# Deeper expert-weight ring and a wider, two-queue final combine in the mixture-of-experts tail

A Trainium2 kernel in raw Bass, reviewed for correctness before it was run.

## The reference

~~~python
import numpy as np
import jax
import jax.numpy as jnp
def _softmax(x, axis=-1):
    return jax.nn.softmax(x, axis=axis)
def _gelu(x):
    return jax.nn.gelu(x, approximate=True)
def _silu(x):
    return jax.nn.silu(x)
def _sigmoid(x):
    return jax.nn.sigmoid(x)
def _layernorm(x, axis=-1, eps=1e-05):
    m = jnp.mean(x, axis=axis, keepdims=True)
    v = jnp.var(x, axis=axis, keepdims=True)
    return (x - m) / jnp.sqrt(v + eps)
def _scatter_add(tgt, idx, src, axis=0):
    return tgt.at[idx].add(src)
def _segment_sum(src, seg, n):
    return jax.ops.segment_sum(src, seg, n)
kernel_name = 'mk_adaln_d1_jaxref_r8_97f226'
def setup_inputs(seed: int=0):
    np.random.seed(seed)
    _w = jnp.asarray
    def _L0_attn_setup():
        import jax, jax.numpy as jnp
        import numpy as np
        LR = 0.001
        def _mlp(params, h):
            W1, b1, W2, b2 = params
            return jax.nn.silu(h @ W1 + b1) @ W2 + b2
        key = jax.random.key(seed)
        ks = jax.random.split(key, 6)
        B, S, D = (8, 256, 128)
        sc = 1.0 / np.sqrt(D)
        x = jax.random.normal(ks[0], (B, S, D), dtype=jnp.float32)
        W_Q = jax.random.normal(ks[1], (D, D), dtype=jnp.float32) * sc
        W_KV = jax.random.normal(ks[2], (D, 2 * D), dtype=jnp.float32) * sc
        W1 = jax.random.normal(ks[3], (D, D), dtype=jnp.float32) * sc
        b1 = jnp.zeros((D,), dtype=jnp.float32)
        W2 = jax.random.normal(ks[4], (D, D), dtype=jnp.float32) * sc
        b2 = jnp.zeros((D,), dtype=jnp.float32)
        return {'x': x, 'W_Q': W_Q, 'W_KV': W_KV, 'W1': W1, 'b1': b1, 'W2': W2, 'b2': b2}
    _L0_attn_in = _L0_attn_setup()
    def _L0_ffn_setup():
        import jax, jax.numpy as jnp
        import numpy as np
        import math
        D_MODEL, D_FF, N_EXPERTS, TOP_K, N_SHARED = (128, 512, 8, 2, 1)
        B, T = (4, 128)
        SCALE = 1.0 / math.sqrt(N_SHARED + TOP_K / N_EXPERTS)
        key = jax.random.key(seed)
        ks = jax.random.split(key, 10)
        s1 = 1.0 / math.sqrt(D_MODEL)
        s2 = 1.0 / math.sqrt(D_FF)
        return {'x': jax.random.normal(ks[0], (B, T, D_MODEL), dtype=jnp.float32), 'w_router': jax.random.normal(ks[1], (N_EXPERTS, D_MODEL), dtype=jnp.float32) * s1, 'W1': jax.random.normal(ks[2], (N_EXPERTS, D_FF, D_MODEL), dtype=jnp.float32) * s1, 'b1': jax.random.normal(ks[3], (N_EXPERTS, D_FF), dtype=jnp.float32) * 0.02, 'W2': jax.random.normal(ks[4], (N_EXPERTS, D_MODEL, D_FF), dtype=jnp.float32) * s2, 'b2': jax.random.normal(ks[5], (N_EXPERTS, D_MODEL), dtype=jnp.float32) * 0.02, 'Ws1': jax.random.normal(ks[6], (D_FF, D_MODEL), dtype=jnp.float32) * s1, 'bs1': jax.random.normal(ks[7], (D_FF,), dtype=jnp.float32) * 0.02, 'Ws2': jax.random.normal(ks[8], (D_MODEL, D_FF), dtype=jnp.float32) * s2, 'bs2': jax.random.normal(ks[9], (D_MODEL,), dtype=jnp.float32) * 0.02}
    _L0_ffn_in = _L0_ffn_setup()
    _L0_c = _w((lambda *s: np.random.randn(*s).astype(np.float32) * 0.05)(4, 128))
    _L0_wmod = _w((lambda *s: np.random.randn(*s).astype(np.float32) * 0.05)(128, 6 * 128) * 128 ** (-0.5))
    _d = {'L0_attn_x': _L0_attn_in['x'], 'L0_attn_W_Q': _L0_attn_in['W_Q'], 'L0_attn_W_KV': _L0_attn_in['W_KV'], 'L0_attn_W1': _L0_attn_in['W1'], 'L0_attn_b1': _L0_attn_in['b1'], 'L0_attn_W2': _L0_attn_in['W2'], 'L0_attn_b2': _L0_attn_in['b2'], 'L0_ffn_w_router': _L0_ffn_in['w_router'], 'L0_ffn_W1': _L0_ffn_in['W1'], 'L0_ffn_b1': _L0_ffn_in['b1'], 'L0_ffn_W2': _L0_ffn_in['W2'], 'L0_ffn_b2': _L0_ffn_in['b2'], 'L0_ffn_Ws1': _L0_ffn_in['Ws1'], 'L0_ffn_bs1': _L0_ffn_in['bs1'], 'L0_ffn_Ws2': _L0_ffn_in['Ws2'], 'L0_ffn_bs2': _L0_ffn_in['bs2'], 'L0_c': _L0_c, 'L0_wmod': _L0_wmod}
    _x0 = _d['L0_attn_x']
    _d['L0_attn_x'] = jax.random.normal(jax.random.fold_in(jax.random.key(seed), 1), (4, 1024, 128), dtype=_x0.dtype)
    del _x0
    return _d
def reference(L0_attn_x, L0_attn_W_Q, L0_attn_W_KV, L0_attn_W1, L0_attn_b1, L0_attn_W2, L0_attn_b2, L0_ffn_w_router, L0_ffn_W1, L0_ffn_b1, L0_ffn_W2, L0_ffn_b2, L0_ffn_Ws1, L0_ffn_bs1, L0_ffn_Ws2, L0_ffn_bs2, L0_c, L0_wmod):
    def _L0_attn_ref(x, W_Q, W_KV, W1, b1, W2, b2):
        import jax, jax.numpy as jnp
        import numpy as np
        LR = 0.001
        def _mlp(params, h):
            W1, b1, W2, b2 = params
            return jax.nn.silu(h @ W1 + b1) @ W2 + b2
        kv = x @ W_KV
        k, v = jnp.split(kv, 2, axis=-1)
        k = jnp.swapaxes(k, 0, 1)
        v = jnp.swapaxes(v, 0, 1)
        def loss_fn(params, k_t, v_t):
            return jnp.mean((_mlp(params, k_t) - v_t) ** 2)
        def step(params, kvt):
            k_t, v_t = kvt
            g = jax.grad(loss_fn)(params, k_t, v_t)
            new_params = tuple((p - LR * gp for p, gp in zip(params, g)))
            return (new_params, None)
        params, _ = jax.lax.scan(step, (W1, b1, W2, b2), (k, v))
        q = x @ W_Q
        return _mlp(params, q)
    def _L0_ffn_ref(x, w_router, W1, b1, W2, b2, Ws1, bs1, Ws2, bs2):
        import jax, jax.numpy as jnp
        import numpy as np
        import math
        D_MODEL, D_FF, N_EXPERTS, TOP_K, N_SHARED = (128, 512, 8, 2, 1)
        B, T = (4, 128)
        SCALE = 1.0 / math.sqrt(N_SHARED + TOP_K / N_EXPERTS)
        logits = jnp.einsum('btd,ed->bte', x, w_router)
        probs = jax.nn.softmax(logits, axis=-1)
        vals, idx = jax.lax.top_k(probs, TOP_K)
        gates = jnp.sum(jax.nn.one_hot(idx, N_EXPERTS, dtype=x.dtype) * vals[..., None], axis=-2)
        hs = jax.nn.gelu(jnp.einsum('btd,fd->btf', x, Ws1) + bs1)
        acc = jnp.einsum('btf,df->btd', hs, Ws2) + bs2
        h = jax.nn.gelu(jnp.einsum('btd,efd->btef', x, W1) + b1)
        y = jnp.einsum('btef,edf->bted', h, W2) + b2
        acc = acc + jnp.einsum('bted,bte->btd', y, gates)
        return SCALE * acc
    x = L0_attn_x
    mod = (_silu(L0_c) @ L0_wmod).reshape(L0_c.shape[0], 6, 1, -1)
    sa, ca, ga, sb, cb, gb = (mod[:, 0], mod[:, 1], mod[:, 2], mod[:, 3], mod[:, 4], mod[:, 5])
    ga = (2 * (ga >= 0) - 1) * jnp.maximum(jnp.abs(ga), 0.25)
    gb = (2 * (gb >= 0) - 1) * jnp.maximum(jnp.abs(gb), 0.25)
    h = _layernorm(x, axis=-1) * (1 + ca) + sa
    x = x + ga * _L0_attn_ref(h, L0_attn_W_Q, L0_attn_W_KV, L0_attn_W1, L0_attn_b1, L0_attn_W2, L0_attn_b2)
    h = _layernorm(x, axis=-1) * (1 + cb) + sb
    x = x + gb * _L0_ffn_ref(h, L0_ffn_w_router, L0_ffn_W1, L0_ffn_b1, L0_ffn_W2, L0_ffn_b2, L0_ffn_Ws1, L0_ffn_bs1, L0_ffn_Ws2, L0_ffn_bs2)
    return x
_drawn_inputs = setup_inputs
def setup_inputs(seed=0):
    import zlib
    import numpy as np
    out = dict(_drawn_inputs(seed))
    spreads = {'L0_attn_b1': (0.0, 0.558), 'L0_attn_b2': (0.0, 0.332)}
    factors = {'L0_attn_W_KV': 8.0,
     'L0_ffn_b1': 42.401,
     'L0_ffn_b2': 28.111,
     'L0_ffn_bs1': 8.0,
     'L0_ffn_bs2': 8.0}
    for name, (base, spread) in spreads.items():
        noise = np.random.default_rng([zlib.crc32(name.encode()), seed]).standard_normal(out[name].shape)
        drawn = base * np.exp(spread * noise) if base else spread * noise
        out[name] = jnp.asarray(drawn.astype(out[name].dtype))
    for name, factor in factors.items():
        out[name] = (out[name] * factor).astype(out[name].dtype)
    return out
~~~

## The kernel before

This version passed the check below.

Parts that the change does not touch are left out, as marked.

~~~python
from contextlib import ExitStack
import concourse.bass as bass
from concourse import mybir
ACT = mybir.ActivationFunctionType
ALU = mybir.AluOpType
F32 = mybir.dt.float32
BF16 = mybir.dt.bfloat16
F32R = mybir.dt.float32r
I32 = mybir.dt.int32
AX_X = mybir.AxisListType.X
P = 128
B, S, D = 4, 1024, 128
STEPS = P // B
CH = S // STEPS
E, F = 8, 512
FT = F // P
GRP = 4
NG = CH // GRP
TOK = GRP * P
LR = 0.001
KAPPA = LR * 2.0 / (B * D)
SCALE = (1 + 2 / E) ** -0.5
EPS = 1e-5
N_H = 3
TOL = 2.0 ** -10
TS = 2 * P
SH = TS
SUB = TS // P
SLAB = 2 * F + FT + D
N_TILES = (2 * B * S) // TS + E - 1
CAP = B * S
N_SH = B * S // SH
XS_ROWS = -(-(E * CAP + (E - 1) * TS) // (8 * P)) * 8 * P
RX = 4
YS_ROWS = 2 * B * S + RX * TS
ROW = D + 4
N_TAB = E + E + E * E + CAP // TS + N_TILES + CH + 8
def program(nc, x, w_q, w_kv, w1, b1, w2, b2, w_router,
            s_w1t, s_b1, s_w2t, s_b2, cond, w_mod, slabs, ident_in, before_in, lower_in, tabs_in, xs, ys, out):
    with ExitStack() as ctx:
        ctx.enter_context(nc.allow_non_contiguous_dma(reason="small transposed operands"))
        def sb(name, shape, dt=F32):
            return ctx.enter_context(nc.sbuf_tensor(name, shape, dt))
        scan_sems, spent = ExitStack(), []
        def sem(name):
            return ctx.enter_context(nc.semaphore(name))
        def scan_sem(name):
            spent.append(scan_sems.enter_context(nc.semaphore(name)))
            return spent[-1]
        bank = [ctx.enter_context(nc.psum_tensor(f"bank{i}", [P, 512], F32)) for i in range(8)]
# ... lines 51 to 89 left out
        slot_i = sb("slot_i", [P, CH, 2], I32)
        etab = sb("etab", [P, N_TILES])
        e_i = sb("e_i", [P, N_TILES], I32)
        row_i = sb("row_i", [P, N_TILES], I32)
        bs2T = sb("bs2T", [P, 1])
        sb1 = sb("sb1", [P, FT])
        cut = {}
        at = 0
        for name, width in (("iota", E), ("down", E), ("tri", E * E), ("step", CAP // TS), ("tile", N_TILES), ("tau", CH), ("dump", 8)):
            cut[name] = tabs[:, at:at + width]
            at += width
        sw = sb("sw", [P, 2, FT, P])
        w1H, w1L, w2H, w2L = (sb(n, [P, FT, P], F32R) for n in ("w1H", "w1L", "w2H", "w2L"))
        block = lambda: nc.Block()
        def phase(stack):
            return lambda name, shape, dt=F32: stack.enter_context(nc.sbuf_tensor(name, shape, dt))
        class LayerNorm:
# ... lines 107 to 142 left out
            def vector(self, dve):
                self.refine(dve)
                with dve.Fori(0, NG // 2) as pair:
                    g = pair * 2
                    for k in range(2):
                        dve.wait_ge(self.tr, g + k + 1)
                        for j in range(GRP):
                            c = (g + k) * GRP + j
                            dve.tensor_scalar(hstage[:, k, j, :], xr[:, c, :], mean[:, bass.ts(c, 1)], rstd[:, bass.ts(c, 1)],
                                              ALU.subtract, ALU.mult).then_inc(self.norm, 1)
            def transpose(self, pe, g, k):
# ... lines 154 to 158 left out
            def scalar(self, act):
# ... lines 160 to 163 left out
                act.wait_ge(modT_ready, 2)
                with act.Fori(0, NG // 2) as pair:
                    g = pair * 2
                    for k in range(2):
                        act.wait_ge(self.tr, g + k + 3)
                        src = bank[k][:, :].rearrange("p (c t) -> p c t", c=GRP)
                        for b in range(B):
                            rows = slice(b * STEPS, (b + 1) * STEPS)
                            cp = nc.scalar.activation(hT[:, bass.ts(g + k, GRP), rows], src[:, :, rows], ACT.Identity,
                                                      bias=modT[:, self.shift, b:b + 1], scale=modT[:, self.shift + 1, b:b + 1])
                        cp.then_inc(self.copied, 1)
        modT_ready = sem("modT_ready")
        with ExitStack() as stack, block() as blk:
# ... lines 177 to 205 left out
            def _(act):
# ... lines 207 to 214 left out
                act.wait_ge(sc_ready, 1)
                nc.scalar.copy(scB[:, :, :], scT[:, :].unsqueeze(2).broadcast_to([P, B, STEPS])).then_inc(sc_ready, 1)
                ln1.scalar(act)
                act.wait_ge(s_w, 32)
# ... lines 219 to 221 left out
            def _(pe):
# ... lines 223 to 233 left out
                pe.sem_inc(ln1.tr, 2)
                with pe.Fori(0, NG // 2) as pair:
                    for k in range(2):
                        ln1.transpose(pe, pair * 2, k)
# ... lines 238 to 282 left out
        RING = 4
        kv = [psb(f"kv{i}", [P, 2 * P]) for i in range(RING)]
        krow = [psb(f"krow{i}", [P, P]) for i in range(RING)]
        G = [psb(f"G{i}", [P, P]) for i in range(RING)]
# ... lines 287 to 299 left out
        HZ, HY, HF, HG, LA, LB, LC, LD = (bank[i] for i in range(8))
        LAb, LBb = bankb[4], bankb[5]
        with block() as blk:
# ... lines 303 to 564 left out
            def _(act):
# ... lines 566 to 571 left out
                def l_at(m, j):
                    if j == 0:
                        act.wait_ge(l_b1, 2 * m + 2)
                    act.wait_ge(l_z, 2 * m + j + 1)
                    nc.scalar.activation(aL[:, :], LA[:, 0:P], ACT.Silu, bias=b1L[:, 0:1]).then_inc(l_a, 1)
                    nc.scalar.activation(tL[:, :], LA[:, 0:P], ACT.Tanh, bias=b1hL[:, 0:1], scale=0.5).then_inc(l_t, 1)
                def l_arow_(m, j):
                    act.wait_ge(l_T, 2 * m + j + 1)
# ... lines 580 to 583 left out
                def h_at(c, i):
                    if i == 0:
                        act.wait_ge(h_b1, 2 * c + 2)
                    act.wait_ge(h_z, N_H * c + i + 1)
                    nc.scalar.activation(aH[:, :], HZ[:, 0:P], ACT.Silu, bias=b1c[:, 0:1]).then_inc(h_a, 1)
                    nc.scalar.activation(tH[:, :], HZ[:, 0:P], ACT.Tanh, bias=b1h[:, 0:1], scale=0.5).then_inc(h_t, 1)
                def h_arow_(c, i):
                    act.wait_ge(h_Ta, N_H * c + i + 1)
# ... lines 592 to 829 left out
        with block() as blk:
# ... lines 831 to 834 left out
            w_step = sem("w_step")
            def holding(eng):
                return eng.value_load(count[0:1, 0:1], min_val=0, max_val=4 * P)
            def steps(eng, body):
                with eng.Fori(0, CH) as c:
                    with eng.Fori(0, STEPS) as j:
# ... lines 841 to 874 left out
            def _(act):
                with act.If(holding(act) < 4 * P):
                    def step(c, j, n):
                        act.wait_ge(k_step, n + 1)
                        nc.scalar.copy(k4[:, :], bank[0][:, 0:2 * B]).then_inc(kc_step, 1)
                        act.wait_ge(z_step, n + 1)
                        nc.scalar.activation(a4[:, :], bank[1][:, 0:B], ACT.Silu, bias=b1c[:, 0:1]).then_inc(a_step, 1)
                        nc.scalar.activation(t4[:, :], bank[1][:, 0:B], ACT.Tanh, bias=b1h[:, 0:1],
                                             scale=0.5).then_inc(t_step, 1)
# ... lines 884 to 920 left out
        with ExitStack() as stack, block() as blk:
# ... lines 922 to 936 left out
            def _(pe):
# ... lines 938 to 959 left out
                hidden(NG - 1, 1)
                result(NG - 2, 0)
                result(NG - 1, 1)
            @blk.scalar
            def _(act):
# ... lines 965 to 968 left out
                act.sem_inc(o_ready, 2)
                with act.Fori(0, NG // 2) as pair:
                    g = pair * 2
                    for k in range(2):
                        act.wait_ge(qz_ready, g + k + 1)
                        act.wait_ge(o_ready, g + k + 1)
                        nc.scalar.activation(qa[k][:, :], bank[2 + k][:, :], ACT.Silu, bias=b1c[:, 0:1]).then_inc(qa_ready, 1)
            @blk.vector
            def _(dve):
# ... lines 978 to 981 left out
                def times_gate(g, k):
                    dve.wait_ge(o_ready, g + 3)
                    dve.wait_ge(x1_ready, g + 1)
                    dve.tensor_tensor(t1[k][:, :, :], bank[4 + k][:, :].rearrange("p (c d) -> p c d", c=GRP),
                                      gate[:, 0, :].unsqueeze(1).broadcast_to([P, GRP, D]), ALU.mult).then_inc(o_used, 1)
                def statistics(g):
                    dve.wait_ge(x1_ready, g + 3)
# ... lines 989 to 991 left out
                times_gate(0, 0)
                with dve.Fori(0, NG // 2 - 1) as pair:
                    g = pair * 2
                    times_gate(g + 1, 1)
                    statistics(g)
                    times_gate(g + 2, 0)
                    statistics(g + 1)
                times_gate(NG - 1, 1)
                statistics(NG - 2)
                statistics(NG - 1)
            @blk.gpsimd
            def _(pool):
                pool.sem_inc(x1_ready, 2)
                pool.wait_ge(gab_ready, 1)
                with pool.Fori(0, NG) as g:
                    xs = xr[:, bass.ts(g, GRP), :]
                    pool.tensor_tensor(xs, xs, gab[:, :].unsqueeze(1).broadcast_to([P, GRP, D]), ALU.add).then_inc(xg_ready, 1)
                pool.wait_ge(xg_ready, NG)
                with pool.Fori(0, NG // 2) as pair:
                    for k in range(2):
                        g = pair * 2 + k
                        pool.wait_ge(o_used, g + 3)
                        xs = xr[:, bass.ts(g, GRP), :]
                        pool.tensor_tensor(xs, t1[k][:, :, :], xs, ALU.add).then_inc(x1_ready, 1)
        scan_sems.close()
        tail = ExitStack()
        hrow = phase(tail)("hrow", [P, CH, ROW])
        with ExitStack() as stack, block() as blk:
# ... lines 1020 to 1025 left out
            tri = psb("tri", [P, E, E])
            past = psb("past", [P, N_TILES, E])
            first, rowf = psb("first", [P, N_TILES]), psb("rowf", [P, N_TILES])
            ln2 = LayerNorm("ln2", 2)
            centred, placed, turned, hT_ready = sem("centred"), sem("placed"), sem("turned"), sem("hT_ready")
# ... lines 1031 to 1033 left out
            def _(pe):
                def route(g):
# ... lines 1036 to 1039 left out
                    return mm
                for g in range(NG):
                    pe.wait_ge(placed, (g + 1) * GRP)
                    if g >= 2:
# ... lines 1044 to 1047 left out
                    if g:
                        route(g - 1)
                route(NG - 1).then_inc(lg_ready, 1)
                pe.wait_ge(sel_ready, 1)
                pe.matmul(bank[3][:, 0:CH * E], lowerb[:, :], selb[:, :, :].rearrange("p c e -> p (c e)"),
                          start=True, stop=False, skip_group_check=True)
                after = bank[3][:, 0:(CH + 1) * E].rearrange("p (c e) -> p c e", e=E)
                for c in range(CH):
                    mm = pe.matmul(after[:, c + 1:CH + 1, :], onesq[:, :],
                                   selb[:, c, :].unsqueeze(1).broadcast_to([P, CH - c, E]),
                                   start=False, stop=(c == CH - 1), skip_group_check=True)
                mm.then_inc(pos_ready, 1)
            @blk.scalar
            def _(act):
                act.wait_ge(ln2.var_ready, 1)
                nc.scalar.activation(tmp[:, :], var[:, :], ACT.Sqrt).then_inc(ln2.std_ready, 1)
                nc.scalar.preload_act_table_set("exp_and_others")
                for g in range(NG):
                    act.wait_ge(turned, g + 1)
                    nc.scalar.copy(hT[:, g * GRP:(g + 1) * GRP, :].rearrange("p c t -> p (c t)"),
# ... lines 1068 to 1075 left out
            def _(dve):
# ... lines 1077 to 1089 left out
                centre(0)
                for g in range(NG):
                    if g + 1 < NG:
                        centre(g + 1)
                    place(g)
                n = [0]
                def link(ins):
                    ins.then_inc(step, 1)
                    n[0] += 1
                    dve.wait_ge(step, n[0])
                bc = lambda t: t[:, :].unsqueeze(2).broadcast_to([P, CH, E])
                row = lambda name: cut[name].unsqueeze(1).broadcast_to([P, CH, E])
                dve.wait_ge(lg_copied, 1)
                link(dve.tensor_reduce(top1[:, :], lg[:, :, :], AX_X, ALU.max))
# ... lines 1104 to 1132 left out
                link(dve.tensor_copy(cnt[:, :], bank[3][:, CH * E:(CH + 1) * E]))
                link(dve.tensor_tensor(over[:, :, :], cnt[:, :].unsqueeze(2).broadcast_to([P, E, CAP // TS]),
                                       cut["step"].unsqueeze(1).broadcast_to([P, E, CAP // TS]), ALU.is_gt))
                link(dve.tensor_reduce(need[:, :], over[:, :, :], AX_X, ALU.add))
                link(dve.tensor_tensor(tri[:, :, :], need[:, :].unsqueeze(1).broadcast_to([P, E, E]),
                                       cut["tri"].rearrange("p (a b) -> p a b", b=E), ALU.mult))
                link(dve.tensor_reduce(last[:, :], tri[:, :, :], AX_X, ALU.add))
                link(dve.tensor_tensor(past[:, :, :], cut["tile"].unsqueeze(2).broadcast_to([P, N_TILES, E]),
                                       last[:, :].unsqueeze(1).broadcast_to([P, N_TILES, E]), ALU.is_ge))
                link(dve.tensor_reduce(etab[:, :], past[:, :, :], AX_X, ALU.add))
                link(dve.tensor_tensor(past[:, :, :], past[:, :, :], need[:, :].unsqueeze(1).broadcast_to([P, N_TILES, E]), ALU.mult))
                link(dve.tensor_reduce(first[:, :], past[:, :, :], AX_X, ALU.add))
                link(dve.tensor_tensor(rowf[:, :], cut["tile"], first[:, :], ALU.subtract))
                link(dve.tensor_scalar(rowf[:, :], rowf[:, :], float(TS), None, ALU.mult))
                link(dve.scalar_tensor_tensor(out=rowf[:, :], in0=etab[:, :], scalar=float(CAP), in1=rowf[:, :],
                                              op0=ALU.mult, op1=ALU.add))
                dve.tensor_copy(row_i[:, :], rowf[:, :])
                dve.tensor_scalar(e_i[:, :], etab[:, :], float(E - 1), None, ALU.min)
        HALF = FT // 2
        with block() as blk:
            psb = phase(tail)
            hgH, hgL = ([psb(f"{n}{i}", [P, SH], F32R) for i in range(2)] for n in ("hgH", "hgL"))
            hx = [psb(f"hx{i}", [P, HALF, SH]) for i in range(2)]
            hhH, hhL = ([psb(f"{n}{i}", [P, FT, SH], F32R) for i in range(2)] for n in ("hhH", "hhL"))
            yT = [psb(f"yT{i}", [P, SH]) for i in range(2)]
            ysh = psb("ysh", [P, SUB, D])
            xt = [psb(f"xt{i}", [P, SUB, ROW]) for i in range(RX)]
            slab = [psb(f"slab{i}", [P, SLAB]) for i in range(3)]
            hg = [psb(f"hg{i}", [P, TS]) for i in range(2)]
            hid = [psb(f"hid{i}", [P, FT, TS]) for i in range(2)]
            yb = [psb(f"yb{i}", [P, SUB, D]) for i in range(2)]
            yo = [psb(f"yo{i}", [P, SUB, D]) for i in range(RX)]
            row2 = psb("row2", [P, SUB])
            gt = [psb(f"gt{i}", [P, SUB]) for i in range(RX)]
            dst = [psb(f"dst{i}", [P, SUB], I32) for i in range(RX)]
            yg = [psb(f"yg{i}", [P, GRP, 2 * D]) for i in range(RX)]
            s_disp = sem("s_disp")
            s_xt, s_sc, s_yg = ([sem(f"{n}{i}") for i in range(RX)] for n in ("s_xt", "s_sc", "s_yg"))
            s_slab = [sem(f"s_slab{i}") for i in range(3)]
            hgH_ready, hgL_ready = sem("hgH_ready"), sem("hgL_ready")
            u_ready, x_ready, hi_ready, h_ready = sem("up_ready"), sem("gelu_ready"), sem("hi_ready"), sem("hid_ready")
            y_ready, yt_ready, ty_ready, post_ready = sem("down_ready"), sem("yt_ready"), sem("ty_ready"), sem("post_ready")
            sh_ready, meta_step, meta_ready = sem("sh_ready"), sem("meta_step"), sem("meta_ready")
            sum_ready, scaled_ready, fin_ready, s_out = sem("sum_ready"), sem("scaled_ready"), sem("fin_ready"), sem("s_out")
            e_tx, e_hg, e_u, e_x, e_y, e_yb, e_yo = (sem(f"e_{n}") for n in "tx hg u x y yb yo".split())
            out_v = [out[b].rearrange("(c t) d -> t c d", t=STEPS) for b in range(B)]
            ys_v = ys[0:2 * B * S, :].rearrange("(c p k) d -> p c (k d)", p=P, k=2)
            def store(sp, g):
                sp.wait_ge(fin_ready, g + 1)
                for b in range(B):
                    sp.dma_start(out_v[b][:, g * GRP:(g + 1) * GRP, :],
                                 xr[b * STEPS:(b + 1) * STEPS, g * GRP:(g + 1) * GRP, :]).then_inc(s_out, 16)
            def u_half(t, n):
                return bank[2 * (t % 2) + n // HALF][:, (n % HALF) * SH:(n % HALF + 1) * SH]
            def turned_half(t):
                return bank[6 + t % 2][:, 0:SH]
            def e_half(j, n):
                return bank[2 * (j % 2) + n // HALF][:, (n % HALF) * TS:(n % HALF + 1) * TS]
            def fed(j):
                return bank[6 + j % 2][:, 0:TS]
            @blk.sync
            def _(sp):
                def weights(j):
                    if j >= 3:
                        sp.wait_ge(e_yb, j - 2)
                    e = sp.value_load(e_i[0:1, j:j + 1], min_val=0, max_val=E - 1)
                    sp.dma_start(slab[j % 3][:, :], slabs[:, bass.ds(e, 1), :].rearrange("p o w -> p (o w)")).then_inc(s_slab[j % 3], 16)
                for j in range(3):
                    weights(j)
                sp.wait_ge(s_disp, 16 * 2 * CH)
                for j in range(N_TILES):
                    if j >= RX:
                        sp.wait_ge(e_tx, j - RX + 1)
                        sp.wait_ge(meta_ready, j - RX + 1)
                    row = sp.value_load(row_i[0:1, j:j + 1], min_val=0, max_val=XS_ROWS - TS)
                    sp.dma_start(xt[j % RX][:, :, :], xs[bass.ds(row, TS), :].rearrange("(s p) w -> p s w", p=P)).then_inc(s_xt[j % RX], 16)
                    if j >= RX:
                        weights(j - 1)
                weights(N_TILES - 1)
                for r in range(RX):
                    sp.wait_ge(s_sc[r], 16 * SUB * len(range(r, N_TILES, RX)))
                for g in range(NG):
                    if g >= RX:
                        sp.wait_ge(fin_ready, g - RX + 1)
                    sp.dma_start(yg[g % RX][:, :, :], ys_v[:, g * GRP:(g + 1) * GRP, :]).then_inc(s_yg[g % RX], 16)
                    if g >= RX - 1:
                        store(sp, g - RX + 1)
                for g in range(NG - RX + 1, NG):
                    store(sp, g)
                sp.wait_ge(s_out, 16 * B * NG)
            @blk.tensor
            def _(pe):
                def up(t):
                    pe.wait_ge(hgL_ready, t + 1)
                    if t >= 2:
                        pe.wait_ge(x_ready, FT * (t - 1))
                    for n in range(FT):
                        for m, (w, h) in enumerate(((w1H, hgH), (w1H, hgL), (w1L, hgH))):
                            mm = pe.matmul(u_half(t, n), w[:, n, :], h[t % 2][:, :], start=(m == 0), stop=(m == 2))
                        if n % HALF == HALF - 1:
                            mm.then_inc(u_ready, 1)
                def down(t):
                    if t >= 2:
                        pe.wait_ge(yt_ready, t - 1)
                    for n in range(FT):
                        pe.wait_ge(h_ready, 2 * t + n // HALF + 1)
                        for m, (w, h) in enumerate(((w2H, hhH), (w2H, hhL), (w2L, hhH))):
                            mm = pe.matmul(bank[4 + t % 2][:, 0:SH], w[:, n, :], h[t % 2][:, n, :],
                                           start=(n == 0 and m == 0), stop=(n == FT - 1 and m == 2))
                    mm.then_inc(y_ready, 1)
                def turn(t):
                    pe.wait_ge(yt_ready, t + 1)
                    if t >= 2:
                        pe.wait_ge(post_ready, t - 1)
                    for s in range(SUB):
                        tr = pe.transpose(turned_half(t)[:, s * P:(s + 1) * P], yT[t % 2][:, s * P:(s + 1) * P], ident[:, :])
                    tr.then_inc(ty_ready, 1)
                def feed(j):
                    pe.wait_ge(s_xt[j % RX], 16 * (j // RX + 1))
                    if j >= 2:
                        pe.wait_ge(e_hg, j - 1)
                    for s in range(SUB):
                        tr = pe.transpose(fed(j)[:, s * P:(s + 1) * P], xt[j % RX][:, s, 0:D], ident[:, :])
                    tr.then_inc(e_tx, 1)
                def e_up(j):
                    pe.wait_ge(s_slab[j % 3], 16 * (j // 3 + 1))
                    pe.wait_ge(e_hg, j + 1)
                    if j >= 2:
                        pe.wait_ge(e_x, FT * (j - 1))
                    for n in range(FT):
                        mm = pe.matmul(e_half(j, n), slab[j % 3][:, n * P:(n + 1) * P], hg[j % 2][:, :], start=True, stop=True)
                        if n % HALF == HALF - 1:
                            mm.then_inc(e_u, 1)
                def e_down(j):
                    if j >= 2:
                        pe.wait_ge(e_yb, j - 1)
                    for s in range(SUB):
                        for n in range(FT):
                            if s == 0:
                                pe.wait_ge(e_x, FT * j + n + 1)
                            mm = pe.matmul(bank[4 + j % 2][:, s * D:(s + 1) * D], hid[j % 2][:, n, s * P:(s + 1) * P],
                                           slab[j % 3][:, F + n * P:F + (n + 1) * P], start=(n == 0), stop=(n == FT - 1))
                    mm.then_inc(e_y, 1)
                up(0)
                for t in range(N_SH):
                    if t + 1 < N_SH:
                        up(t + 1)
                    if t:
                        turn(t - 1)
                    down(t)
                turn(N_SH - 1)
                pe.wait_ge(x_ready, FT * N_SH)
                pe.wait_ge(post_ready, N_SH)
                feed(0)
                feed(1)
                e_up(0)
                for j in range(N_TILES):
                    if j + 2 < N_TILES:
                        feed(j + 2)
                    if j + 1 < N_TILES:
                        e_up(j + 1)
                    e_down(j)
            @blk.scalar
            def _(act):
                def high(t):
                    if t >= 2:
                        act.wait_ge(u_ready, 2 * (t - 1))
                    src = hT[:, t * SUB:(t + 1) * SUB, :].rearrange("p c t -> p (c t)")
                    nc.scalar.copy(hgH[t % 2][:, :], src).then_inc(hgH_ready, 1)
                def gelu(t):
                    for n in range(FT):
                        a = n // HALF
                        act.wait_ge(u_ready, 2 * t + a + 1)
                        if t:
                            act.wait_ge(h_ready, 2 * (t - 1) + a + 1)
                        nc.scalar.activation(hx[a][:, n % HALF, :], u_half(t, n),
                                             ACT.Gelu_apprx_tanh, bias=sb1[:, n:n + 1]).then_inc(x_ready, 1)
                def evacuate(t):
                    act.wait_ge(y_ready, t + 1)
                    if t >= 2:
                        act.wait_ge(ty_ready, t - 1)
                    nc.scalar.activation(yT[t % 2][:, :], bank[4 + t % 2][:, 0:SH], ACT.Identity,
                                         bias=bs2T[:, 0:1]).then_inc(yt_ready, 1)
                def e_gelu(j):
                    if j >= 2:
                        act.wait_ge(e_y, j - 1)
                    for n in range(FT):
                        act.wait_ge(e_u, 2 * j + n // HALF + 1)
                        nc.scalar.activation(hid[j % 2][:, n, :], e_half(j, n), ACT.Gelu_apprx_tanh,
                                             bias=slab[j % 3][:, 2 * F + n:2 * F + n + 1]).then_inc(e_x, 1)
                nc.scalar.preload_act_table_set("gelu_apprx_tanh_and_others")
                high(0)
                high(1)
                gelu(0)
                for t in range(N_SH):
                    if t + 2 < N_SH:
                        high(t + 2)
                    if t + 1 < N_SH:
                        gelu(t + 1)
                    evacuate(t)
                for j in range(N_TILES):
                    e_gelu(j)
            @blk.vector
            def _(dve):
                def low(t):
                    dve.wait_ge(hgH_ready, t + 1)
                    src = hT[:, t * SUB:(t + 1) * SUB, :].rearrange("p c t -> p (c t)")
                    if t >= 2:
                        dve.wait_ge(u_ready, 2 * (t - 1))
                    dve.tensor_tensor(hgL[t % 2][:, :], src, hgH[t % 2][:, :].bitcast(F32), ALU.subtract).then_inc(hgL_ready, 1)
                def split(t):
                    if t >= 2:
                        dve.wait_ge(y_ready, t - 1)
                    for a in range(2):
                        dve.wait_ge(x_ready, FT * t + (a + 1) * HALF)
                        hi, lo = (h[t % 2][:, a * HALF:(a + 1) * HALF, :] for h in (hhH, hhL))
                        dve.tensor_copy(hi, hx[a][:, :, :]).then_inc(hi_ready, 1)
                        dve.wait_ge(hi_ready, 2 * t + a + 1)
                        dve.tensor_tensor(lo, hx[a][:, :, :], hi.bitcast(F32), ALU.subtract).then_inc(h_ready, 1)
                def post(t):
                    dve.wait_ge(ty_ready, t + 1)
                    dve.tensor_tensor(ysh[:, :, :], turned_half(t).rearrange("p (s d) -> p s d", s=SUB),
                                      gate[:, 1, :].unsqueeze(1).broadcast_to([P, SUB, D]), ALU.mult).then_inc(post_ready, 1)
                    dve.wait_ge(post_ready, t + 1)
                    xc = xr[:, t * SUB:(t + 1) * SUB, :]
                    dve.tensor_tensor(xc, ysh[:, :, :], xc, ALU.add).then_inc(sh_ready, 1)
                    dve.wait_ge(sh_ready, t + 1)
                def e_high(j):
                    dve.wait_ge(e_tx, j + 1)
                    if j >= 2:
                        dve.wait_ge(e_u, 2 * (j - 1))
                    dve.tensor_copy(hg[j % 2][:, :], fed(j)).then_inc(e_hg, 1)
                def meta(j):
                    r = j % RX
                    if j >= RX:
                        dve.wait_ge(s_sc[r], 16 * SUB * (j // RX))
                    e = etab[:, j:j + 1]
                    dve.scalar_tensor_tensor(out=row2[:, :], in0=xt[r][:, :, D + 1], scalar=e, in1=xt[r][:, :, D],
                                             op0=ALU.not_equal, op1=ALU.add)
                    dve.scalar_tensor_tensor(out=gt[r][:, :], in0=xt[r][:, :, D + 1], scalar=e, in1=xt[r][:, :, D + 3],
                                             op0=ALU.not_equal, op1=ALU.mult).then_inc(meta_step, 1)
                    dve.wait_ge(meta_step, j + 1)
                    dve.tensor_tensor(dst[r][:, :], row2[:, :], cut["dump"][:, SUB * r:SUB * (r + 1)], ALU.min)
                    dve.tensor_tensor(gt[r][:, :], xt[r][:, :, D + 2], gt[r][:, :], ALU.add).then_inc(meta_ready, 1)
                    dve.wait_ge(meta_ready, j + 1)
                def e_post(j):
                    r = j % RX
                    dve.wait_ge(e_y, j + 1)
                    dve.tensor_tensor(yb[j % 2][:, :, :], bank[4 + j % 2][:, 0:SUB * D].rearrange("p (s d) -> p s d", s=SUB),
                                      slab[j % 3][:, 2 * F + FT:SLAB].unsqueeze(1).broadcast_to([P, SUB, D]), ALU.add).then_inc(e_yb, 1)
                    dve.wait_ge(e_yb, j + 1)
                    dve.wait_ge(meta_ready, j + 1)
                    for s in range(SUB):
                        dve.tensor_scalar(yo[r][:, s, :], yb[j % 2][:, s, :], gt[r][:, s:s + 1], None, ALU.mult).then_inc(e_yo, 1)
                low(0)
                low(1)
                split(0)
                for t in range(N_SH):
                    if t + 2 < N_SH:
                        low(t + 2)
                    if t + 1 < N_SH:
                        split(t + 1)
                    if t:
                        post(t - 1)
                post(N_SH - 1)
                for j in range(2):
                    e_high(j)
                    meta(j)
                for j in range(N_TILES):
                    if j + 2 < N_TILES:
                        e_high(j + 2)
                        meta(j + 2)
                    e_post(j)
                for g in range(NG):
                    r = g % RX
                    dve.wait_ge(s_yg[r], 16 * (g // RX + 1))
                    dve.tensor_tensor(yg[r][:, :, 0:D], yg[r][:, :, 0:D], yg[r][:, :, D:2 * D], ALU.add).then_inc(sum_ready, 1)
                    dve.wait_ge(sum_ready, g + 1)
                    dve.tensor_tensor(yg[r][:, :, 0:D], yg[r][:, :, 0:D], gate[:, 1, :].unsqueeze(1).broadcast_to([P, GRP, D]),
                                      ALU.mult).then_inc(scaled_ready, 1)
            @blk.gpsimd
            def _(pool):
                for c in range(CH):
                    for k in range(2):
                        pool.indirect_dma_start(out=xs[:, :], out_offset=bass.IndirectOffsetOnAxis(ap=slot_i[:, c, k:k + 1], axis=0),
                                                in_=hrow[:, c, :], in_offset=None).then_inc(s_disp, 16)
                def scatter(j):
                    r = j % RX
                    pool.wait_ge(meta_ready, j + 1)
                    for s in range(SUB):
                        pool.wait_ge(e_yo, SUB * j + s + 1)
                        pool.indirect_dma_start(out=ys[:, :], out_offset=bass.IndirectOffsetOnAxis(ap=dst[r][:, s:s + 1], axis=0),
                                                in_=yo[r][:, s, :], in_offset=None).then_inc(s_sc[r], 16)
                for j in range(N_TILES):
                    scatter(j)
                pool.wait_ge(sh_ready, N_SH)
                for g in range(NG):
                    pool.wait_ge(scaled_ready, g + 1)
                    xc = xr[:, g * GRP:(g + 1) * GRP, :]
                    pool.tensor_tensor(xc, yg[g % RX][:, :, 0:D], xc, ALU.add).then_inc(fin_ready, 1)
        tail.close()
_INS = ['L0_attn_x', 'L0_attn_W_Q', 'L0_attn_W_KV', 'L0_attn_W1', 'L0_attn_b1', 'L0_attn_W2', 'L0_attn_b2',
        'L0_ffn_w_router', 'L0_ffn_W1', 'L0_ffn_b1', 'L0_ffn_W2', 'L0_ffn_b2', 'L0_ffn_Ws1', 'L0_ffn_bs1',
        'L0_ffn_Ws2', 'L0_ffn_bs2', 'L0_c', 'L0_wmod']
def kernel(**inputs):
    import numpy as _np
    import concourse.bacc as _bacc
    from concourse import mybir as _mybir
    from concourse.bass_utils import run_bass_kernel_spmd as _run
    nc = _bacc.Bacc("TRN2", target_bir_lowering=False, num_devices=1)
    arrays, args = {}, []
    step = _np.arange(P) % STEPS
    given = {name: _np.ascontiguousarray(inputs[name]) for name in _INS}
    ew1, eb1, ew2, eb2 = (given.pop(f"L0_ffn_{n}") for n in ("W1", "b1", "W2", "b2"))
    given["slabs"] = _np.ascontiguousarray(_np.concatenate([
        ew1.transpose(2, 0, 1), ew2.reshape(E, D, FT, P).transpose(3, 0, 2, 1).reshape(P, E, F),
        eb1.reshape(E, FT, P).transpose(2, 0, 1), _np.broadcast_to(eb2, (P, E, D))], axis=2))
    given["L0_ffn_Ws1"] = _np.ascontiguousarray(given["L0_ffn_Ws1"].reshape(FT, P, D).transpose(2, 0, 1))
    given["L0_ffn_Ws2"] = _np.ascontiguousarray(given["L0_ffn_Ws2"].reshape(D, FT, P).transpose(2, 1, 0))
    given["ident"] = _np.eye(P, dtype=_np.float32)
    given["before"] = (step[:, None] < step[None, :]).astype(_np.float32)
    given["lower"] = (_np.arange(P)[:, None] < _np.arange(P)[None, :]).astype(_np.float32)
    experts = _np.arange(E)
    given["tabs"] = _np.concatenate([
        _np.broadcast_to(_np.concatenate([experts, E - experts, (experts[:, None] >= experts[None, :]).reshape(-1),
                                          TS * _np.arange(CAP // TS), _np.arange(N_TILES)]), (P, N_TAB - CH - 8)),
        2 * (_np.arange(CH)[None, :] * P + _np.arange(P)[:, None]),
        2 * B * S + _np.arange(P)[:, None] + P * _np.arange(8)[None, :]], axis=1).astype(_np.float32)
    for name, a in given.items():
        arrays[f"in_{name}_dram"] = a
        args.append(nc.dram_tensor(f"in_{name}_dram", a.shape, _mybir.dt.from_np(a.dtype), kind="ExternalInput").ap())
    out = nc.dram_tensor("out_0_dram", (B, S, D), F32, kind="ExternalOutput").ap()
    xs = nc.dram_tensor("xs", (XS_ROWS, ROW), F32, kind="Internal").ap()
    ys = nc.dram_tensor("ys", (YS_ROWS, D), F32, kind="Internal").ap()
# ... lines 1467 to 1470 left out
~~~

## The change

The expert phase should prefetch weights further ahead: the slab ring grows from three to RW = 5 buffers, each with its own DMA semaphore, and the refill schedule on the sync queue is shifted to match. The final combine gets one yg buffer and one semaphore per group, so no gather load has to wait for an earlier group to drain. Loads and stores of even groups stay on the sync engine and odd groups move to the scalar engine, so the two queues share the issue cost.

~~~diff
--- before.py
+++ after.py
@@ -31,8 +31,9 @@
 CAP = B * S
 N_SH = B * S // SH
 XS_ROWS = -(-(E * CAP + (E - 1) * TS) // (8 * P)) * 8 * P
 RX = 4
+RW = 5
 YS_ROWS = 2 * B * S + RX * TS
 ROW = D + 4
 N_TAB = E + E + E * E + CAP // TS + N_TILES + CH + 8
 def program(nc, x, w_q, w_kv, w1, b1, w2, b2, w_router,
@@ -1156,32 +1157,38 @@
             hhH, hhL = ([psb(f"{n}{i}", [P, FT, SH], F32R) for i in range(2)] for n in ("hhH", "hhL"))
             yT = [psb(f"yT{i}", [P, SH]) for i in range(2)]
             ysh = psb("ysh", [P, SUB, D])
             xt = [psb(f"xt{i}", [P, SUB, ROW]) for i in range(RX)]
-            slab = [psb(f"slab{i}", [P, SLAB]) for i in range(3)]
+            slab = [psb(f"slab{i}", [P, SLAB]) for i in range(RW)]
             hg = [psb(f"hg{i}", [P, TS]) for i in range(2)]
             hid = [psb(f"hid{i}", [P, FT, TS]) for i in range(2)]
             yb = [psb(f"yb{i}", [P, SUB, D]) for i in range(2)]
             yo = [psb(f"yo{i}", [P, SUB, D]) for i in range(RX)]
             row2 = psb("row2", [P, SUB])
             gt = [psb(f"gt{i}", [P, SUB]) for i in range(RX)]
             dst = [psb(f"dst{i}", [P, SUB], I32) for i in range(RX)]
-            yg = [psb(f"yg{i}", [P, GRP, 2 * D]) for i in range(RX)]
+            yg = [psb(f"yg{i}", [P, GRP, 2 * D]) for i in range(NG)]
             s_disp = sem("s_disp")
-            s_xt, s_sc, s_yg = ([sem(f"{n}{i}") for i in range(RX)] for n in ("s_xt", "s_sc", "s_yg"))
-            s_slab = [sem(f"s_slab{i}") for i in range(3)]
+            s_xt, s_sc = ([sem(f"{n}{i}") for i in range(RX)] for n in ("s_xt", "s_sc"))
+            s_yg = [sem(f"s_yg{i}") for i in range(NG)]
+            s_slab = [sem(f"s_slab{i}") for i in range(RW)]
             hgH_ready, hgL_ready = sem("hgH_ready"), sem("hgL_ready")
             u_ready, x_ready, hi_ready, h_ready = sem("up_ready"), sem("gelu_ready"), sem("hi_ready"), sem("hid_ready")
             y_ready, yt_ready, ty_ready, post_ready = sem("down_ready"), sem("yt_ready"), sem("ty_ready"), sem("post_ready")
             sh_ready, meta_step, meta_ready = sem("sh_ready"), sem("meta_step"), sem("meta_ready")
             sum_ready, scaled_ready, fin_ready, s_out = sem("sum_ready"), sem("scaled_ready"), sem("fin_ready"), sem("s_out")
             e_tx, e_hg, e_u, e_x, e_y, e_yb, e_yo = (sem(f"e_{n}") for n in "tx hg u x y yb yo".split())
             out_v = [out[b].rearrange("(c t) d -> t c d", t=STEPS) for b in range(B)]
             ys_v = ys[0:2 * B * S, :].rearrange("(c p k) d -> p c (k d)", p=P, k=2)
-            def store(sp, g):
-                sp.wait_ge(fin_ready, g + 1)
+            def all_scattered(eng):
+                for r in range(RX):
+                    eng.wait_ge(s_sc[r], 16 * SUB * len(range(r, N_TILES, RX)))
+            def load(eng, g):
+                eng.dma_start(yg[g][:, :, :], ys_v[:, g * GRP:(g + 1) * GRP, :]).then_inc(s_yg[g], 16)
+            def store(eng, g):
+                eng.wait_ge(fin_ready, g + 1)
                 for b in range(B):
-                    sp.dma_start(out_v[b][:, g * GRP:(g + 1) * GRP, :],
+                    eng.dma_start(out_v[b][:, g * GRP:(g + 1) * GRP, :],
                                  xr[b * STEPS:(b + 1) * STEPS, g * GRP:(g + 1) * GRP, :]).then_inc(s_out, 16)
             def u_half(t, n):
                 return bank[2 * (t % 2) + n // HALF][:, (n % HALF) * SH:(n % HALF + 1) * SH]
             def turned_half(t):
@@ -1192,33 +1199,27 @@
                 return bank[6 + j % 2][:, 0:TS]
             @blk.sync
             def _(sp):
                 def weights(j):
-                    if j >= 3:
-                        sp.wait_ge(e_yb, j - 2)
+                    if j >= RW:
+                        sp.wait_ge(e_yb, j - RW + 1)
                     e = sp.value_load(e_i[0:1, j:j + 1], min_val=0, max_val=E - 1)
-                    sp.dma_start(slab[j % 3][:, :], slabs[:, bass.ds(e, 1), :].rearrange("p o w -> p (o w)")).then_inc(s_slab[j % 3], 16)
-                for j in range(3):
+                    sp.dma_start(slab[j % RW][:, :], slabs[:, bass.ds(e, 1), :].rearrange("p o w -> p (o w)")).then_inc(s_slab[j % RW], 16)
+                for j in range(RW):
                     weights(j)
                 sp.wait_ge(s_disp, 16 * 2 * CH)
                 for j in range(N_TILES):
                     if j >= RX:
                         sp.wait_ge(e_tx, j - RX + 1)
                         sp.wait_ge(meta_ready, j - RX + 1)
                     row = sp.value_load(row_i[0:1, j:j + 1], min_val=0, max_val=XS_ROWS - TS)
                     sp.dma_start(xt[j % RX][:, :, :], xs[bass.ds(row, TS), :].rearrange("(s p) w -> p s w", p=P)).then_inc(s_xt[j % RX], 16)
-                    if j >= RX:
-                        weights(j - 1)
-                weights(N_TILES - 1)
-                for r in range(RX):
-                    sp.wait_ge(s_sc[r], 16 * SUB * len(range(r, N_TILES, RX)))
-                for g in range(NG):
-                    if g >= RX:
-                        sp.wait_ge(fin_ready, g - RX + 1)
-                    sp.dma_start(yg[g % RX][:, :, :], ys_v[:, g * GRP:(g + 1) * GRP, :]).then_inc(s_yg[g % RX], 16)
-                    if g >= RX - 1:
-                        store(sp, g - RX + 1)
-                for g in range(NG - RX + 1, NG):
+                    if 3 <= j < N_TILES - 2:
+                        weights(j + RW - 3)
+                all_scattered(sp)
+                for g in range(0, NG, 2):
+                    load(sp, g)
+                for g in range(0, NG, 2):
                     store(sp, g)
                 sp.wait_ge(s_out, 16 * B * NG)
             @blk.tensor
             def _(pe):
@@ -1254,14 +1255,14 @@
                     for s in range(SUB):
                         tr = pe.transpose(fed(j)[:, s * P:(s + 1) * P], xt[j % RX][:, s, 0:D], ident[:, :])
                     tr.then_inc(e_tx, 1)
                 def e_up(j):
-                    pe.wait_ge(s_slab[j % 3], 16 * (j // 3 + 1))
+                    pe.wait_ge(s_slab[j % RW], 16 * (j // 3 + 1))
                     pe.wait_ge(e_hg, j + 1)
                     if j >= 2:
                         pe.wait_ge(e_x, FT * (j - 1))
                     for n in range(FT):
-                        mm = pe.matmul(e_half(j, n), slab[j % 3][:, n * P:(n + 1) * P], hg[j % 2][:, :], start=True, stop=True)
+                        mm = pe.matmul(e_half(j, n), slab[j % RW][:, n * P:(n + 1) * P], hg[j % 2][:, :], start=True, stop=True)
                         if n % HALF == HALF - 1:
                             mm.then_inc(e_u, 1)
                 def e_down(j):
                     if j >= 2:
@@ -1270,9 +1271,9 @@
                         for n in range(FT):
                             if s == 0:
                                 pe.wait_ge(e_x, FT * j + n + 1)
                             mm = pe.matmul(bank[4 + j % 2][:, s * D:(s + 1) * D], hid[j % 2][:, n, s * P:(s + 1) * P],
-                                           slab[j % 3][:, F + n * P:F + (n + 1) * P], start=(n == 0), stop=(n == FT - 1))
+                                           slab[j % RW][:, F + n * P:F + (n + 1) * P], start=(n == 0), stop=(n == FT - 1))
                     mm.then_inc(e_y, 1)
                 up(0)
                 for t in range(N_SH):
                     if t + 1 < N_SH:
@@ -1318,9 +1319,9 @@
                         act.wait_ge(e_y, j - 1)
                     for n in range(FT):
                         act.wait_ge(e_u, 2 * j + n // HALF + 1)
                         nc.scalar.activation(hid[j % 2][:, n, :], e_half(j, n), ACT.Gelu_apprx_tanh,
-                                             bias=slab[j % 3][:, 2 * F + n:2 * F + n + 1]).then_inc(e_x, 1)
+                                             bias=slab[j % RW][:, 2 * F + n:2 * F + n + 1]).then_inc(e_x, 1)
                 nc.scalar.preload_act_table_set("gelu_apprx_tanh_and_others")
                 high(0)
                 high(1)
                 gelu(0)
@@ -1331,8 +1332,13 @@
                         gelu(t + 1)
                     evacuate(t)
                 for j in range(N_TILES):
                     e_gelu(j)
+                all_scattered(act)
+                for g in range(1, NG, 2):
+                    load(act, g)
+                for g in range(1, NG, 2):
+                    store(act, g)
             @blk.vector
             def _(dve):
                 def low(t):
                     dve.wait_ge(hgH_ready, t + 1)
@@ -1378,9 +1384,9 @@
                 def e_post(j):
                     r = j % RX
                     dve.wait_ge(e_y, j + 1)
                     dve.tensor_tensor(yb[j % 2][:, :, :], bank[4 + j % 2][:, 0:SUB * D].rearrange("p (s d) -> p s d", s=SUB),
-                                      slab[j % 3][:, 2 * F + FT:SLAB].unsqueeze(1).broadcast_to([P, SUB, D]), ALU.add).then_inc(e_yb, 1)
+                                      slab[j % RW][:, 2 * F + FT:SLAB].unsqueeze(1).broadcast_to([P, SUB, D]), ALU.add).then_inc(e_yb, 1)
                     dve.wait_ge(e_yb, j + 1)
                     dve.wait_ge(meta_ready, j + 1)
                     for s in range(SUB):
                         dve.tensor_scalar(yo[r][:, s, :], yb[j % 2][:, s, :], gt[r][:, s:s + 1], None, ALU.mult).then_inc(e_yo, 1)
@@ -1403,10 +1409,10 @@
                         e_high(j + 2)
                         meta(j + 2)
                     e_post(j)
                 for g in range(NG):
-                    r = g % RX
-                    dve.wait_ge(s_yg[r], 16 * (g // RX + 1))
+                    r = g
+                    dve.wait_ge(s_yg[g], 16)
                     dve.tensor_tensor(yg[r][:, :, 0:D], yg[r][:, :, 0:D], yg[r][:, :, D:2 * D], ALU.add).then_inc(sum_ready, 1)
                     dve.wait_ge(sum_ready, g + 1)
                     dve.tensor_tensor(yg[r][:, :, 0:D], yg[r][:, :, 0:D], gate[:, 1, :].unsqueeze(1).broadcast_to([P, GRP, D]),
                                       ALU.mult).then_inc(scaled_ready, 1)
@@ -1428,9 +1434,9 @@
                 pool.wait_ge(sh_ready, N_SH)
                 for g in range(NG):
                     pool.wait_ge(scaled_ready, g + 1)
                     xc = xr[:, g * GRP:(g + 1) * GRP, :]
-                    pool.tensor_tensor(xc, yg[g % RX][:, :, 0:D], xc, ALU.add).then_inc(fin_ready, 1)
+                    pool.tensor_tensor(xc, yg[g][:, :, 0:D], xc, ALU.add).then_inc(fin_ready, 1)
         tail.close()
 _INS = ['L0_attn_x', 'L0_attn_W_Q', 'L0_attn_W_KV', 'L0_attn_W1', 'L0_attn_b1', 'L0_attn_W2', 'L0_attn_b2',
         'L0_ffn_w_router', 'L0_ffn_W1', 'L0_ffn_b1', 'L0_ffn_W2', 'L0_ffn_b2', 'L0_ffn_Ws1', 'L0_ffn_bs1',
         'L0_ffn_Ws2', 'L0_ffn_bs2', 'L0_c', 'L0_wmod']
~~~

## The check

The check is the build for the chip, then a run in the instruction-level simulator with its race detector on. The run must end, and the outputs must be finite and agree with the reference within bounds. The ways it can end:

A. it passes
B. a data race: two accesses to the same memory (SBUF, PSUM or DRAM) that nothing orders, a PSUM bank conflict among them
C. a semaphore race: a wait that different increments can meet, or an increment or clear that is not ordered with a wait and can change what the wait sees
D. deadlock or hang: instructions wait on each other for ever, whether the build finds the cycle, the simulator stops, or the run times out
E. NaN or inf turns up in an output or on the way
F. wrong values: finite, but they differ from the reference by more than the check allows
G. a read of memory that was never written or still holds another tile's data, or an access out of bounds
H. the build refuses the kernel: no space, an operand or instruction that the hardware rules do not allow, or a check of the builder such as low-precision accumulation
I. the chip stops the program with an error

## The review, before the run

Constants: CH = 32, NG = 8, TS = 256, N_TILES = 8192/256 + 7 = 39, RX = 4, RW = 5.

**Slab ring, load to first use.** This is the riskiest place.
- The writer is `weights(j)` on sync. It fills `slab[j % RW]` and adds 16 to `s_slab[j % RW]`, so each semaphore gets 16 once every five tiles. When tile j's weights have landed, its semaphore holds 16 * (j // 5 + 1).
- The reader is `e_up`, and its wait is `pe.wait_ge(s_slab[j % RW], 16 * (j // 3 + 1))`. The index uses the new ring size; the threshold still divides by 3.
- For j = 0, 1, 2 the threshold is 16, which is right.
- For j = 3 it is 32 on `s_slab[3]`. Only `weights(3)` has added to that semaphore, so it holds 16. The next 16 comes from `weights(8)`.

**Whether `weights(8)` can arrive.** It is issued in the sync loop at j = 6, after `sp.wait_ge(e_yb, j - RW + 1)`, which for tile 8 needs `e_yb` >= 4, meaning `e_post(3)` has run.
- `e_post(3)` waits `e_y` >= 4, which is `e_down(3)`. That comes after `e_up(3)` in the tensor engine's program, so the chain closes on itself.
- Sync stops even earlier. The tensor loop at j = 2 runs `feed(4)`, then `e_up(3)`, then `e_down(2)`. With `e_up(3)` blocked, `e_down(2)` never issues and `e_yb` stays at 2.
- `weights(5)` needs 1 and passes. `weights(6)` needs 2 and passes. `weights(7)` needs 3 and blocks.
- The others follow: scalar waits in `e_gelu(3)` for `e_u` >= 7, vector in `e_post(2)` for `e_y` >= 3, and gpsimd in `scatter(2)` for `e_yo` >= 5. No remaining engine can raise any of these.

**Work before the stall.**
- `feed(4)` needs xt tile 4. Sync loads it at j = 4, before it issues `weights(6)`, so it is available.
- The prelude now issues five loads into five distinct slabs, with no reuse. `e_i` was written in the previous block.
- `weights(5)` overwrites slab[0] after `e_yb` >= 1. `e_post(0)` follows `e_y`; `e_down(0)` follows all four `e_x` of tile 0, and `e_up(0)` precedes those. Tensor, scalar and vector reads of slab[0] are therefore ordered before the refill.
- No new race appears ahead of the stall.

**Refill range.** `if 3 <= j < N_TILES - 2` issues tiles 5 to 38 exactly once, and the prelude covers 0 to 4. With a divisor of RW this schedule would not deadlock: xt tile 4 precedes `weights(6)`, and xt tile 5 follows it but needs only `e_post(1)` done.

**Combine, not reached.**
- Each `s_yg[g]` gets one DMA of 16, and vector waits 16.
- Each yg buffer is used once, so dropping the reuse wait is sound.
- `all_scattered` counts 16 * SUB * uses per ring slot, as before, and both issuing queues call it.
- Each `store` waits `fin_ready` >= g + 1. `s_out` is raised from two queues, but the only wait is for the full total 16 * 4 * 8, so completion order does not matter.
- Scalar issues its loads after `e_gelu` for every tile. Nothing in the expert phase depends on those loads.

**Space.** The slabs add 2 * 4624 bytes and yg adds 4 * 4096, about 25 KiB per partition. The visible tail tensors come to roughly 118 KiB. The SBUF page of the Trainium skill gives about 208 KiB usable per partition. With xr (16 KiB), hT (17 KiB) and the smaller tensors this should fit, though some allocations are not shown. Six extra semaphores look affordable, since the scan semaphores are closed first.

**Dtypes, shapes, PSUM banks and numerics** are unchanged.

Least trust: the threshold in `e_up`'s slab wait. It demands a second fill of slab 3 before that slab has been used once.

A 2%, B 1%, C 2%, D 90%, E 0.5%, F 0.5%, G 0.5%, H 3%, I 0.5%.
Forecast: D.

## The result

The version deadlocked.

~~~text
DeadlockException: Deadlock detected!
simulate(): machine quiescent with 10 timeline(s) still parked — deadlock:
  core 0 I-3685: parked on SemWait { wait: SyncWait { sync_type: semaphore, id: 161, ant_name: Some("e_yb"), wait_mode: sem_ge_imm, wait_value: Some(3), wait_reg: None }, receive_overhead_ns: 0 }
  core 0 I-5341: parked on SemWait { wait: SyncWait { sync_type: semaphore, id: 245, ant_name: Some("s_slab3"), wait_mode: sem_ge_imm, wait_value: Some(32), wait_reg: None }, receive_overhead_ns: 12 }
  core 0 I-6502: parked on SemWait { wait: SyncWait { sync_type: semaphore, id: 164, ant_name: Some("e_u"), wait_mode: sem_ge_imm, wait_value: Some(7), wait_reg: None }, receive_overhead_ns: 8 }
  core 0 I-6504: parked on DeviceAcquire { device: Engine { engine: Activation, component: WAIT_STAGE }, role: OTHER, parts: DeviceParts { mask: 65535, mode: 0 } }
  core 0 I-6506: parked on DeviceAcquire { device: Engine { engine: Activation, component: WAIT_STAGE }, role: OTHER, parts: DeviceParts { mask: 65535, mode: 0 } }
  core 0 I-6508: parked on DeviceAcquire { device: Engine { engine: Activation, component: WAIT_STAGE }, role: OTHER, parts: DeviceParts { mask: 65535, mode: 0 } }
  core 0 I-6510: parked on DeviceAcquire { device: Engine { engine: Activation, component: WAIT_STAGE }, role: OTHER, parts: DeviceParts { mask: 65535, mode: 0 } }
  core 0 I-7179: parked on SemWait { wait: SyncWait { sync_type: semaphore, id: 162, ant_name: Some("e_y"), wait_mode: sem_ge_imm, wait_value: Some(3), wait_reg: None }, receive_overhead_ns: 7 }
  core 0 I-7181: parked on DeviceAcquire { device: Engine { engine: DVE, component: WAIT_STAGE }, role: OTHER, parts: DeviceParts { mask: 65535, mode: 0 } }
  core 0 I-7987: parked on SemWait { wait: SyncWait { sync_type: semaphore, id: 160, ant_name: Some("e_yo"), wait_mode: sem_ge_imm, wait_value: Some(5), wait_reg: None }, receive_overhead_ns: 8 }
  Core 0: PE waits for SP, SP waits for DVE, DVE waits for PE.
  The program has branches, so an instruction said to be still to come may never run.
  Core 0: PE is stuck at I-5341 (EventSemaphore, just before kernel.py:1264): s_slab3 (Sem245) is 16 and must be >= 32. SP I-3728 (DMACopy, kernel.py:1206) would add 16, but comes 15 instructions after I-3685, where SP is stuck; 6 more instructions would add to it.
  Core 0: SP is stuck at I-3685 (TensorLoad, kernel.py:1205): e_yb (Sem161) is 2 and must be >= 3. DVE I-7179 (TensorTensor, kernel.py:1387) would add 1, but DVE is stuck at it; 36 more instructions would add to it.
[cut]
~~~

## The repair

A later version passed the same check. Against the failing version:

~~~diff
--- before.py
+++ after.py
@@ -1250,19 +1250,19 @@
                     tr.then_inc(ty_ready, 1)
                 def feed(j):
                     pe.wait_ge(s_xt[j % RX], 16 * (j // RX + 1))
                     if j >= 2:
                         pe.wait_ge(e_hg, j - 1)
                     for s in range(SUB):
                         tr = pe.transpose(fed(j)[:, s * P:(s + 1) * P], xt[j % RX][:, s, 0:D], ident[:, :])
                     tr.then_inc(e_tx, 1)
                 def e_up(j):
-                    pe.wait_ge(s_slab[j % RW], 16 * (j // 3 + 1))
+                    pe.wait_ge(s_slab[j % RW], 16 * (j // RW + 1))
                     pe.wait_ge(e_hg, j + 1)
                     if j >= 2:
                         pe.wait_ge(e_x, FT * (j - 1))
                     for n in range(FT):
                         mm = pe.matmul(e_half(j, n), slab[j % RW][:, n * P:(n + 1) * P], hg[j % 2][:, :], start=True, stop=True)
                         if n % HALF == HALF - 1:
                             mm.then_inc(e_u, 1)
                 def e_down(j):
                     if j >= 2:
~~~

## Why

**The lines.** The change makes the slab ring RW = 5 deep. `weights(j)` now ends in `.then_inc(s_slab[j % RW], 16)`, so each semaphore counts one fill per five tiles. The reader became `pe.wait_ge(s_slab[j % RW], 16 * (j // 3 + 1))`: the index follows the new depth, but the divisor is still the old depth.

**The arithmetic.**
- Tiles 0 to 2 ask for 16, which is right.
- Tile 3 asks for 16 * (3 // 3 + 1) = 32 on `s_slab[3]`. Only `weights(3)` has added to it, so it holds 16.
- The tool reports the same: `s_slab3 (Sem245) is 16 and must be >= 32`.
- The fills of that slab are tiles 3, 8, 13, 18, 23, 28, 33 and 38, eight in all. After the first, seven remain. The message names one increment still to come and `6 more instructions would add to it`, so the one it names is `weights(8)`.

**The cycle, in code order.**
- Tensor engine: the trip j = 2 runs `feed(4)`, then `e_up(3)`, then `e_down(2)`. The wait in `e_up(3)` stands before `e_down(2)`, which would raise `e_y` to 3.
- Vector engine: `e_post(2)` waits for `e_y` >= 3, and its addition would raise `e_yb` to 3.
- Sync engine: the trip j = 5 calls `weights(7)`, and the trip j = 6 calls `weights(8)`. `weights(7)` waits for `e_yb` >= 7 - 5 + 1 = 3, before `weights(8)`.

So the tensor engine waits for sync, sync for vector, and vector for the tensor engine. The tool prints `PE waits for SP, SP waits for DVE, DVE waits for PE.`

The other parked waits follow. `e_u` at 7 is the first `e_u` wait of `e_gelu(3)`, since 2 * 3 + 0 + 1 = 7. `e_yo` at 5 is the first `e_yo` wait of `scatter(2)`, since 2 * 2 + 0 + 1 = 5. The entries parked on `WAIT_STAGE` are Activation and DVE instructions held at those engines' wait stages.

**No refill schedule could save it.** Each semaphore gets at most 8 * 16 = 128 in the whole phase, while tile 38 asks for 16 * (38 // 3 + 1) = 208. Earlier refills could at best move the stall to a later tile.

**The repair.** It changes one line, the threshold to `16 * (j // RW + 1)`. That is exactly the count once `weights(j)` has landed. It is a cure and not a loosened wait. `weights(j + 5)` first waits for `e_yb` >= j + 1, so a later fill of the same slab cannot stand in for the one awaited. The repaired version passed the same check, race detector included.

**What has nothing to do with it.** The refill schedule `if 3 <= j < N_TILES - 2`, the eight `yg` buffers with their semaphores, and the split of loads and stores between sync and scalar are all unchanged in the version that passed. The failing run never reached the combine.

**Not settled.** The output is cut after the sync engine's entry. Whether the deeper ring and second queue save time is shown by no run above.

## On a chip

The fault would also hang a chip, because the missing increments follow from the program and not from how the simulator models time. This rests on the code, and on the Trainium skill's page on debugging hangs, which lists unsatisfiable semaphore waits as a cause of kernel hangs and says the runtime gives up at its execution timeout. No chip run is shown.

## The review in hindsight

The forecast was right in letter and in cause. The deciding step was to set the increment's rate against the wait's divisor: "The index uses the new ring size; the threshold still divides by 3." It then put numbers in for the first tile where the two disagree, 32 asked against 16 held.

The review did not stop at the mismatch. It asked whether the second fill could still arrive, placed `weights(7)`, `e_up(3)` and `e_post(2)` in each engine's order, and found the loop. The five semaphore waits it named, with their values, are the ones the tool printed: `s_slab3` 32, `e_yb` 3, `e_u` 7, `e_y` 3 and `e_yo` 5.

Its remark that "With a divisor of RW this schedule would not deadlock" was borne out by the repaired run. One thing it could have added: tile 38 asks for 208 from a semaphore that never exceeds 128, which proves the hang without tracing any engine.

## What to carry to other kernels

When a ring changes depth, find every place the old depth stands, including the divisors in wait thresholds and not only the slot indices. For each semaphore of the ring, compare increments with thresholds at the first trip past the smaller of the two depths, and compare the last threshold with the total ever added. A threshold above that total, in a wait that the program must pass, is a hang whatever the schedule.
